# A change to a kernel

A Trainium2 kernel in raw Bass. Each change is traced through the code before it is run; then its result is given, and at the end why.

## The kernel

This version passes the check below. Parts that the changes do not touch are left out, as marked.

~~~python
from contextlib import ExitStack
import concourse.bass as bass
from concourse import mybir
P = 128
F32 = mybir.dt.float32
F32R = mybir.dt.float32r
I32 = mybir.dt.int32
ALU = mybir.AluOpType
ACT = mybir.ActivationFunctionType
AX_X = mybir.AxisListType.X
CHUNK = 512
TILES = CHUNK // P
EPS = 1e-5
RSQRT_MAGIC = 0x5F3759DF
NEWTON_STEPS = 3
def build(nc, x, Wq, Wk, Wv, Wo, Wf1, Wf2, Wg1, Wg2, norm_weight, gate_w,
          we_gate, we_up, we_down, sw_gate, sw_up, sw_down, out):
    _, TOKENS, E = x.shape
    D = Wf1.shape[1]
    HEADS = E // D
    NE, _, FD = we_gate.shape
    NX = NE + 1
    CHUNKS = TOKENS // CHUNK
    SCALE = float(D) ** -0.5
    ROWS = [(j, min(P, FD - j)) for j in range(0, FD, P)]
    NJ = len(ROWS)
# ... lines 27 to 32 stand in the diff
            return ctx.enter_context(nc.sbuf_tensor(name, shape, dt))
        def bank(name):
            return ctx.enter_context(nc.psum_tensor(name, [P, CHUNK], F32))
        def sem(name):
            return ctx.enter_context(nc.semaphore(name))
        w_out = sb("w_out", [P, E])
# ... lines 39 to 41 left out
        norm_w = sb("norm_w", [P, 1])
# ... lines 43 to 46 left out
        vrep_hi = sb("vrep_hi", [P, D, E], F32R)
        vrep_lo = sb("vrep_lo", [P, D, E], F32R)
# ... lines 49 to 52 left out
        down_hi = sb("down_hi", [P, NX, NJ, E], F32R)
        down_lo = sb("down_lo", [P, NX, NJ, E], F32R)
        ident = sb("ident", [P, P])
        head_of = sb("head_of", [P, HEADS])
# ... lines 57 to 71 stand in the diff
        k = sb("k", [P, CHUNK])
        f = sb("f", [P, CHUNK])
        g = sb("g", [P, CHUNK])
        state = sb("state", [P, 2, CHUNK])
# ... lines 76 to 78 left out
        qs_lo = sb("qs_lo", [P, 2, CHUNK], F32R)
        og = sb("og", [P, CHUNK])
        rs_rows = sb("rs_rows", [HEADS, CHUNK])
# ... lines 82 to 92 stand in the diff
        ff = sb("ff", [P, 2 * CHUNK])
        ff_hi = sb("ff_hi", [P, 2 * CHUNK], F32R)
        ff_lo = sb("ff_lo", [P, 2 * CHUNK], F32R)
        xs = sb("xs", [P, 2, CHUNK])
        xs_hi = sb("xs_hi", [P, 2, CHUNK], F32R)
        xs_lo = sb("xs_lo", [P, 2, CHUNK], F32R)
        sg = sb("sg", [P, 2, CHUNK])
        h = sb("h", [P, 2, CHUNK])
        h_hi = sb("h_hi", [P, 3, CHUNK], F32R)
        h_lo = sb("h_lo", [P, 3, CHUNK], F32R)
# ... lines 103 to 109 stand in the diff
        up_ps = [bank("up_ps0"), bank("up_ps1")]
        y_ps = bank("y_ps")
        w_ps = bank("w_ps")
        a_ps = bank("a_ps")
        o_ps = bank("o_ps")
        a_tok = a_ps[:].rearrange("p (i e) -> p i e", e=E)
        w_tok = w_ps[:].rearrange("p (i e) -> p i e", e=E)
        x_in_landed = [sem(f"x_in_landed{c}") for c in range(CHUNKS)]
        attn_w_landed = sem("attn_w_landed")
        small_w_landed = sem("small_w_landed")
        expert_landed = [sem(f"expert_landed{e}") for e in range(NX)]
        out_stored = sem("out_stored")
        pool_const = sem("pool_const")
# ... lines 123 to 129 stand in the diff
        attn_w_hi = sem("attn_w_hi")
        attn_w_ready = sem("attn_w_ready")
# ... lines 132 to 134 left out
        xn_made = sem("xn_made")
# ... lines 136 to 142 left out
        og_made = sem("og_made")
        sq_made = sem("sq_made")
        sq_summed = sem("sq_summed")
        rs_made = sem("rs_made")
        rs_turned = sem("rs_turned")
        rs_copied = sem("rs_copied")
        rs_spread = sem("rs_spread")
        on_made = sem("on_made")
        attn_projected = sem("attn_projected")
        attn_read = sem("attn_read")
        x2n_made = sem("x2n_made")
        x2_turned = sem("x2_turned")
        x2_copied = sem("x2_copied")
        x2_lo_made = sem("x2_lo_made")
        logits_made = sem("logits_made")
        z_made = sem("z_made")
        exp_made = sem("exp_made")
        cw_made = sem("cw_made")
        cw_turned = sem("cw_turned")
        cw_hi_made = sem("cw_hi_made")
        cw_lo_made = sem("cw_lo_made")
        v_spread = sem("v_spread")
        kv_made = sem("kv_made")
        scanned = sem("scanned")
# ... lines 167 to 170 left out
        qs_summed = sem("qs_summed")
        cw_spread = sem("cw_spread")
        xs_made = sem("xs_made")
        xs_hi_made = sem("xs_hi_made")
        xs_lo_made = sem("xs_lo_made")
        gate_done = sem("gate_done")
        up_done = sem("up_done")
        silu_done = sem("silu_done")
        h_made = sem("h_made")
        h_hi_made = sem("h_hi_made")
        h_lo_made = sem("h_lo_made")
        down_done = sem("down_done")
        y_copied = sem("y_copied")
# ... lines 184 to 190 stand in the diff
                eng.wait_ge(s, value)
        def cols(c):
            return bass.ds(c * CHUNK, CHUNK)
        def ff_cols(c):
            return bass.ds((c % 2) * CHUNK, CHUNK)
        def tile_of(buf, c, i):
            return buf[:, bass.ds(c * TILES + i, 1), :].squeeze(1)
        def tiles(c):
            return bass.ds(c * TILES, TILES)
        def three(out_ap, w_hi, w_lo, v_hi, v_lo, start=True, stop=True):
# ... lines 201 to 206 stand in the diff
            def load_expert(n):
                landed = expert_landed[n]
                gate, up, down = ((sw_gate, sw_up, sw_down) if n == 0
                                  else (we_gate[n - 1], we_up[n - 1], we_down[n - 1]))
                s = n % STAGE
                if n >= STAGE:
                    sp.wait_ge(expert_lo, n - STAGE + 1)
# ... lines 214 to 223 left out
            for i, w in enumerate((Wq, Wk, Wv)):
                sp.dma_start(raw_qkv[:, i, :], w).then_inc(attn_w_landed, 16)
            load_expert(0)
            for c in range(1, CHUNKS):
                sp.dma_start(x_res[:, c * TILES:(c + 1) * TILES, :],
                             x_tok[:, c * TILES:(c + 1) * TILES, :]).then_inc(x_in_landed[c], 16)
            for n in range(1, NX):
                load_expert(n)
# ... lines 232 to 238 stand in the diff
            nc.gpsimd.memset(ident[:], 0.0)
            nc.gpsimd.memset(head_of[:], 1.0)
            nc.gpsimd.memset(head_rows[:], 1.0)
# ... lines 242 to 257 left out
            nc.gpsimd.affine_select(out=pick_expert_f, in_=pick_expert_f, compare_op=ALU.not_equal,
                                    fill=1.0, base=-LO, pattern=[[-1, NE], [0, P]],
# ... lines 260 to 269 stand in the diff
                    pool.nop(nofuse=True)
                    nc.gpsimd.tensor_copy(carry[:, v:v + 1], state[:, v % 2, CHUNK - 1:CHUNK]).then_inc(carried, 1)
# ... lines 272 to 299 stand in the diff
            act.dma_start(raw_fg1[:, 1, :], Wg1).then_inc(small_w_landed, 16)
# ... lines 301 to 303 left out
            act.dma_start(norm_w[:], norm_weight.rearrange("(p a) -> p a", a=1)).then_inc(small_w_landed, 16)
# ... lines 305 to 311 stand in the diff
                    copy(xn_hi[:], a_ps[:]).then_inc(xn_hi_made, 1)
                if s == 2:
                    act.wait_ge(qk_projected, c + 1)
                    atleast(act, qs_made, D * c)
                    nc.scalar.activation(q[:], a_ps[:], ACT.Silu)
                    nc.scalar.activation(k[:], o_ps[:], ACT.Silu).then_inc(qk_made, 1)
                if s == 3:
                    act.wait_ge(fg_projected, c + 1)
                    atleast(act, og_made, c)
                    nc.scalar.activation(f[:], a_ps[:], ACT.Sigmoid)
                    nc.scalar.activation(g[:], o_ps[:], ACT.Sigmoid).then_inc(fg_made, 1)
                if 5 <= s < 5 + D:
                    v = s - 5
# ... lines 325 to 345 stand in the diff
                if s == 25:
# ... lines 347 to 410 stand in the diff
                    link(chain, c, nc.vector.tensor_tensor(t, t, mh, ALU.mult))
                    last = nc.vector.scalar_tensor_tensor(y, t, 1.5, y, ALU.add, ALU.mult)
# ... lines 413 to 444 stand in the diff
                                            ALU.subtract).then_inc(xn_lo_made, 1)
                if 4 <= s < 4 + D:
                    v = s - 4
                    if v == 0:
# ... lines 449 to 459 stand in the diff
                    nc.vector.tensor_tensor(qs[:, v % 2, :], state[:, v % 2, :], q[:], ALU.mult).then_inc(qs_made, 1)
                if s == 13:
# ... lines 462 to 526 stand in the diff
                atleast(dve, h_lo_made, STEPS * c + max(n - 1, 0))
                nc.vector.tensor_tensor(h[0:r, n % 2, :], sg[0:r, n % 2, :], up_ps[n % 2][0:r, :],
                                        ALU.mult).then_inc(h_made, 1)
# ... lines 530 to 549 stand in the diff
            vl = vrep_lo[:].rearrange("p v (h k) -> p v h k", k=D)
# ... lines 551 to 563 left out
            nc.vector.tensor_tensor(proj_lo[:, 2:4, :], fg, proj_hi[:, 2:4, :].bitcast(F32),
                                    ALU.subtract).then_inc(attn_w_ready, 1)
            nc.vector.memset(pick_v[:].bitcast(F32), 0.0).then_inc(pick_copied, 1)
            dve.wait_ge(pick_copied, 1)
            dve.wait_ge(consts_made, 1)
# ... lines 569 to 598 stand in the diff
                if s == 2:
                    pe.wait_ge(xn_lo_made, c + 1)
# ... lines 601 to 607 stand in the diff
                        pe.wait_ge(attn_w_ready, 2)
                    pe.wait_ge(qk_made, c + 1)
                    three(a_ps[:], proj_hi[:, 2, :], proj_lo[:, 2, :], xn_hi[:], xn_lo[:])
                    three(o_ps[:], proj_hi[:, 3, :], proj_lo[:, 3, :], xn_hi[:], xn_lo[:]).then_inc(fg_projected, 1)
                if 4 <= s < 4 + D:
# ... lines 613 to 667 stand in the diff
                e, j = divmod(n, NJ)
                pe.wait_ge(h_lo_made, STEPS * c + n + 1)
                if n == 0:
# ... lines 671 to 677 stand in the diff
                x_hi, x_lo = ff_hi[:, half], ff_lo[:, half]
# ... lines 679 to 692 stand in the diff
                      x_hi, x_lo).then_inc(gate_done, 1)
                if e >= 1:
                    pe.wait_ge(xs_lo_made, NE * c + e)
                    u_hi, u_lo = xs_hi[:, (e - 1) % 2, :], xs_lo[:, (e - 1) % 2, :]
                else:
                    u_hi, u_lo = x_hi, x_lo
                atleast(pe, h_made, STEPS * c + max(n - 1, 0))
                three(up_ps[n % 2][0:r, :], gu_hi[:, e, 1, row:row + r], gu_lo[:, e, 1, row:row + r],
# ... lines 701 to 714 stand in the diff
                turn(a_ps[0:D, i * E:(i + 1) * E], raw_fg1[:, i, :])
            turn(a_ps[:, 2 * E:2 * E + NE], raw_route[:], NE).then_inc(small_turned, 1)
            pe.wait_ge(small_copied, 1)
            for i in range(2):
# ... lines 719 to 734 stand in the diff
    import numpy as np
# ... lines 736 to 748 left out
~~~

## The check

Each version is built for the chip and then run in the instruction-level simulator with its race detector on. The run must end, and the outputs must be finite and agree with the reference within bounds. A version can fail by a data race, a semaphore race, a deadlock, NaN or inf, wrong values, a read of memory that it has not written, or a refusal by the build. The simulator fills memory that was never written with NaN and refuses most reads of bytes that still belong to an earlier tile.

## Change 1, to the kernel above

~~~diff
--- before.py
+++ after.py
@@ -27,6 +27,14 @@
     STEPS = NX * NJ
     LO = 32
     STAGE = 2
+    HEAD = 5
+    EARLY_AT = {0: [0, 1], 1: [2], 2: [3], 4: [4], 7: [5], 8: [6], 10: [7], 12: [8], 13: [9], 16: [10],
+                18: [11], 19: [12], 20: [13]}
+    LATE_AT = {1: [14], 2: [15], 3: [16], 5: [17], 6: [18], 8: [19], 9: [20], 11: [21], 12: [22], 15: [23],
+               17: [24], 19: [25]}
+    END_AT = {STEPS - HEAD + 1: [0], STEPS - HEAD + 2: [1], STEPS - HEAD + 3: [2], STEPS - HEAD + 4: [3]}
+    EARLY, LATE = range(0, 14), range(14, 26)
+    LATE_STEP = {stage: slot + HEAD for slot, stages in LATE_AT.items() for stage in stages}
     assert E == P and TOKENS % CHUNK == 0 and STEPS % 3 == 0 and NE % 2 == 0
     with ExitStack() as ctx:
         def sb(name, shape, dt=F32):
@@ -57,15 +65,17 @@
         head_rows = sb("head_rows", [HEADS, P])
         pick_v = sb("pick_v", [P, D, E], F32R)
         pick_expert = sb("pick_expert", [LO + NE, NE, P], F32R)
-        order = sb("order", [P, TILES, NE])
         x_res = sb("x_res", [P, TOKENS // P, E])
-        stats = sb("stats", [P, TILES, 6])
+        stats = sb("stats", [P, TOKENS // P, 6])
+        x_mom = sb("x_mom", [P, TOKENS // P, 2])
+        x_rs = sb("x_rs", [P, TOKENS // P])
         moments = sb("moments", [P, TILES, 2])
         var_eps = sb("var_eps", [P, TILES * HEADS])
         minus_half = sb("minus_half", [P, TILES * HEADS])
         rs = sb("rs", [P, TILES * HEADS])
         newton = sb("newton", [P, TILES * HEADS])
         xn = sb("xn", [P, TILES, E])
+        an = sb("an", [P, TILES, E])
         xn_hi = sb("xn_hi", [P, CHUNK], F32R)
         xn_lo = sb("xn_lo", [P, CHUNK], F32R)
         q = sb("q", [P, CHUNK])
@@ -82,11 +92,11 @@
         turns = sb("turns", [P, CHUNK])
         z = sb("z", [P, TILES, NE])
         ez = sb("ez", [P, TILES, NE])
-        prob = sb("prob", [P, TILES, NE])
-        rest = sb("rest", [P, TILES, NE])
+        prob = sb("prob", [P, TILES, 2 * NE])
+        rest = sb("rest", [P, TILES, 2 * NE])
+        best = sb("best", [P, TILES, 8])
+        keys = sb("keys", [P, TILES, 8])
         cand = sb("cand", [P, TILES, NE])
-        first = sb("first", [P, TILES, NE])
-        second = sb("second", [P, TILES, NE])
         cw = sb("cw", [P, TILES, NE])
         top = sb("top", [P, 8, TILES])
         cw_rows = sb("cw_rows", [LO + NE, 2 * CHUNK], F32R)
@@ -103,7 +113,6 @@
         y_t = sb("y_t", [P, CHUNK])
         y_stats = sb("y_stats", [P, TILES, 6])
         y_mom = sb("y_mom", [P, TILES, 2])
-        x_out = sb("x_out", [P, TILES, E])
         raw_qkv = y_t[:, 0:3 * E].rearrange("p (w e) -> p w e", w=3)
         pick_expert_f = xs[0:LO + NE].rearrange("p a b -> p (a b)").rearrange("p (e m) -> p e m", e=NE)
         gate_ps = [bank("gate_ps0"), bank("gate_ps1")]
@@ -123,7 +132,7 @@
         consts_made = sem("consts_made")
         stage_cleared = sem("stage_cleared")
         cw_cleared = sem("cw_cleared")
-        picks_made = sem("picks_made")
+        keys_made = sem("keys_made")
         small_turned = sem("small_turned")
         small_copied = sem("small_copied")
         fg_composed = sem("fg_composed")
@@ -184,7 +193,8 @@
         y_turned = sem("y_turned")
         y_read = sem("y_read")
         x_out_made = sem("x_out_made")
-        attn_chain = sem("attn_chain")
+        x_chain = sem("x_chain")
+        late_chain = sem("late_chain")
         y_chain = sem("y_chain")
         def atleast(eng, s, value):
             if not (isinstance(value, int) and value <= 0):
@@ -201,6 +211,48 @@
             nc.tensor.matmul(out_ap, w_hi, v_hi, start=start, stop=False)
             nc.tensor.matmul(out_ap, w_hi, v_lo, start=False, stop=False)
             return nc.tensor.matmul(out_ap, w_lo, v_hi, start=False, stop=stop)
+        def round_of(c, feed_forward, late, early, end):
+            for slot in range(STEPS):
+                n = slot + HEAD
+                if n < STEPS:
+                    feed_forward(n, c, late is not None)
+                else:
+                    feed_forward(n - STEPS, c + 1, late is not None)
+                for stage in EARLY_AT.get(slot, []) if early else []:
+                    early(stage, c + 2)
+                for stage in LATE_AT.get(slot, []) if late else []:
+                    late(stage, c + 1)
+                for stage in END_AT.get(slot, []):
+                    end(stage, c)
+        def program(eng, feed_forward, late, early, end, expert=None, late_counted=None):
+            split = 0
+            for stage in EARLY:
+                early(stage, 0)
+                if expert and stage in (1, 3, 11, 12):
+                    expert(split)
+                    split += 1
+            for stage in EARLY:
+                if stage + LATE[0] in LATE:
+                    late(stage + LATE[0], 0)
+                early(stage, 1)
+                if expert and stage % 2 == 1 and split < NX:
+                    expert(split)
+                    split += 1
+            if late_counted:
+                late_counted()
+            for n in range(HEAD):
+                feed_forward(n, 0, False)
+            with eng.Fori(0, CHUNKS - 2) as c:
+                round_of(c, feed_forward, late, early, end)
+            round_of(CHUNKS - 2, feed_forward, late, None, end)
+            for n in range(HEAD, STEPS):
+                feed_forward(n, CHUNKS - 1, False)
+            for n in range(2):
+                feed_forward(n, CHUNKS, False)
+            for stage in range(4):
+                end(stage, CHUNKS - 1)
+        def spread_bank(c, v):
+            return gate_ps[0] if isinstance(c, int) and c < 2 and v % 2 else a_ps
         block = ctx.enter_context(nc.Block())
         @block.sync
         def _(sp):
@@ -232,7 +284,7 @@
             out_tok = out[0].rearrange("(i p) e -> p i e", p=P)
             with sp.Fori(0, CHUNKS) as c:
                 sp.wait_ge(x_out_made, c + 1)
-                sp.dma_start(out_tok[:, tiles(c), :], x_out[:]).then_inc(out_stored, 16)
+                sp.dma_start(out_tok[:, tiles(c), :], x_res[:, tiles(c), :]).then_inc(out_stored, 16)
             sp.wait_ge(out_stored, 16 * CHUNKS)
         @block.gpsimd
         def _(pool):
@@ -260,10 +312,9 @@
                                     channel_multiplier=1).then_inc(consts_made, 1)
             nc.gpsimd.memset(raw_down[:], 0.0).then_inc(stage_cleared, 1)
             nc.gpsimd.memset(cw_rows[:].bitcast(F32), 0.0).then_inc(cw_cleared, 1)
-            for e in range(NE):
-                last = nc.gpsimd.memset(order[:, :, e:e + 1], float(NE - e))
-            last.then_inc(picks_made, 1)
-            def attention(s, c):
+            nc.gpsimd.memset(prob[:, :, NE:2 * NE], -1.0)
+            nc.gpsimd.memset(keys[:], -1.0).then_inc(keys_made, 1)
+            def early(s, c):
                 if 5 <= s < 5 + D:
                     v = s - 5
                     pool.wait_ge(scanned, D * c + v + 1)
@@ -272,28 +323,31 @@
                     pool.wait_ge(qs_hi_made, D * c + v + 1)
                     nc.gpsimd.tensor_tensor(qs_lo[:, v % 2, :], qs[:, v % 2, :], qs_hi[:, v % 2, :].bitcast(F32),
                                             ALU.subtract).then_inc(qs_lo_made, 1)
-            def split_low(n, c):
-                pool.wait_ge(h_hi_made, STEPS * c + n + 1)
-                nc.gpsimd.tensor_tensor(h_lo[:, n % 3, :], h[:, n % 2, :], h_hi[:, n % 3, :].bitcast(F32),
-                                        ALU.subtract).then_inc(h_lo_made, 1)
-            def expert_low(n):
+            def late(s, c):
+                pass
+            def end(s, c):
+                pass
+            def feed_forward(n, c, beside):
+                if isinstance(c, int) and c == CHUNKS and n == 1:
+                    return
+                if n >= 1 or not (isinstance(c, int) and c == 0):
+                    before = (n - 1) % STEPS
+                    pool.wait_ge(h_hi_made, STEPS * c + n)
+                    nc.gpsimd.tensor_tensor(h_lo[:, before % 3, :], h[:, before % 2, :],
+                                            h_hi[:, before % 3, :].bitcast(F32),
+                                            ALU.subtract).then_inc(h_lo_made, 1)
+                e, j = divmod(n, NJ)
+                if j == 1 and e < NE and not (isinstance(c, int) and c == CHUNKS):
+                    pool.wait_ge(xs_hi_made, NE * c + e + 1)
+                    nc.gpsimd.tensor_tensor(xs_lo[:, e % 2, :], xs[:, e % 2, :], xs_hi[:, e % 2, :].bitcast(F32),
+                                            ALU.subtract).then_inc(xs_lo_made, 1)
+            def expert(n):
                 pool.wait_ge(expert_hi, n + 1)
                 s = n % STAGE
                 nc.gpsimd.tensor_tensor(gu_lo[:, n], raw_gu[:, s], gu_hi[:, n].bitcast(F32), ALU.subtract)
                 nc.gpsimd.tensor_tensor(down_lo[:, n], raw_down[:, s], down_hi[:, n].bitcast(F32),
                                         ALU.subtract).then_inc(expert_lo, 1)
-            for s in range(STEPS):
-                attention(s, 0)
-                if s % 2 == 0 and s // 2 < NX:
-                    expert_low(s // 2)
-            with pool.Fori(0, CHUNKS - 1) as c:
-                for n in range(STEPS):
-                    if n >= 1:
-                        split_low(n - 1, c)
-                    attention(n, c + 1)
-                split_low(STEPS - 1, c)
-            for n in range(STEPS):
-                split_low(n, CHUNKS - 1)
+            program(pool, feed_forward, late, early, end, expert)
         @block.scalar
         def _(act):
             act.dma_start(raw_fg1[:, 0, :], Wf1).then_inc(small_w_landed, 16)
@@ -305,7 +359,7 @@
             act.dma_start(w_out[:], Wo).then_inc(small_w_landed, 16)
             def copy(dst, src):
                 return nc.scalar.activation(dst, src, ACT.Copy)
-            def attention(s, c):
+            def early(s, c):
                 if s == 1:
                     act.wait_ge(xn_turned, c + 1)
                     atleast(act, v_spread, D * c)
@@ -325,21 +379,21 @@
                     act.wait_ge(qs_made, D * c + v + 1)
                     atleast(act, qs_summed, D * c + v - 1)
                     copy(qs_hi[:, v % 2, :], qs[:, v % 2, :]).then_inc(qs_hi_made, 1)
+            def late(s, c):
                 if s == 14:
                     act.wait_ge(og_made, c + 1)
-                    atleast(act, sq_summed, c)
+                    atleast(act, logits_made, c)
                     nc.scalar.activation(turns[:], og[:], ACT.Square).then_inc(sq_made, 1)
                 if s == 15:
                     act.wait_ge(rs_turned, c + 1)
                     atleast(act, rs_spread, c)
-                    copy(rs_rows[:], a_ps[0:HEADS, :]).then_inc(rs_copied, 1)
+                    copy(rs_rows[:], w_ps[0:HEADS, :]).then_inc(rs_copied, 1)
                 if s == 21:
                     act.wait_ge(x2_turned, c + 1)
-                    atleast(act, down_done, STEPS * (c - 1))
                     half = ff_cols(c)
-                    copy(turns[:], a_ps[:])
-                    copy(ff[:, half], a_ps[:])
-                    copy(ff_hi[:, half], a_ps[:]).then_inc(x2_copied, 1)
+                    copy(turns[:], w_ps[:])
+                    copy(ff[:, half], w_ps[:])
+                    copy(ff_hi[:, half], w_ps[:]).then_inc(x2_copied, 1)
                 if s == 23:
                     act.wait_ge(z_made, c + 1)
                     nc.scalar.activation(ez[:], z[:], ACT.Exp).then_inc(exp_made, 1)
@@ -347,64 +401,50 @@
                     act.wait_ge(cw_turned, c + 1)
                     if isinstance(c, int):
                         act.wait_ge(cw_cleared, 1)
-                    copy(cw_rows[0:NE, ff_cols(c)], a_ps[0:NE, :]).then_inc(cw_hi_made, 1)
-            def high(n, c):
-                act.wait_ge(h_made, STEPS * c + n + 1)
-                atleast(act, down_done, STEPS * c + max(n - 2, 0))
-                copy(h_hi[:, n % 3, :], h[:, n % 2, :]).then_inc(h_hi_made, 1)
-            def feed_forward(n, c):
-                act.wait_ge(gate_done, STEPS * c + n + 1)
-                atleast(act, h_made, STEPS * c + max(n - 1, 0))
-                r = ROWS[n % NJ][1]
-                nc.scalar.activation(sg[0:r, n % 2, :], gate_ps[n % 2][0:r, :], ACT.Silu).then_inc(silu_done, 1)
-                if n >= 1:
-                    high(n - 1, c)
+                    copy(cw_rows[0:NE, ff_cols(c)], w_ps[0:NE, :]).then_inc(cw_hi_made, 1)
+            def feed_forward(n, c, beside):
+                if not (isinstance(c, int) and c == CHUNKS):
+                    act.wait_ge(gate_done, STEPS * c + n + 1)
+                    atleast(act, h_made, STEPS * c + max(n - 1, 0))
+                    r = ROWS[n % NJ][1]
+                    nc.scalar.activation(sg[0:r, n % 2, :], gate_ps[n % 2][0:r, :], ACT.Silu).then_inc(silu_done, 1)
+                elif n == 1:
+                    return
+                if n >= 1 or not (isinstance(c, int) and c == 0):
+                    before = (n - 1) % STEPS
+                    act.wait_ge(h_made, STEPS * c + n)
+                    atleast(act, down_done, STEPS * c + n - 3)
+                    copy(h_hi[:, before % 3, :], h[:, before % 2, :]).then_inc(h_hi_made, 1)
                 e, j = divmod(n, NJ)
                 if j == 1 and e < NE:
                     act.wait_ge(xs_made, NE * c + e + 1)
-                    atleast(act, up_done, STEPS * c + max(NJ * (e - 1) + NJ, 0) if e >= 2 else STEPS * c)
+                    atleast(act, up_done, STEPS * c + (NJ * e if e >= 2 else 0))
                     copy(xs_hi[:, e % 2, :], xs[:, e % 2, :]).then_inc(xs_hi_made, 1)
-            def feed_forward_end(c):
-                high(STEPS - 1, c)
-                act.wait_ge(down_done, STEPS * (c + 1))
-                atleast(act, y_turned, c)
-                copy(y_t[:], y_ps[:]).then_inc(y_copied, 1)
-            def expert_high(n):
+            def end(s, c):
+                if s == 0:
+                    act.wait_ge(down_done, STEPS * (c + 1))
+                    copy(y_t[:], y_ps[:]).then_inc(y_copied, 1)
+            def expert(n):
                 act.wait_ge(expert_landed[n], 64)
                 if n == 0:
                     act.wait_ge(stage_cleared, 1)
                 s = n % STAGE
                 copy(gu_hi[:, n], raw_gu[:, s])
                 copy(down_hi[:, n], raw_down[:, s]).then_inc(expert_hi, 1)
-            for s in range(STEPS):
-                attention(s, 0)
-                if s % 2 == 0 and s // 2 < NX:
-                    expert_high(s // 2)
-            with act.Fori(0, CHUNKS - 1) as c:
-                for n in range(STEPS):
-                    feed_forward(n, c)
-                    attention(n, c + 1)
-                feed_forward_end(c)
-            for n in range(STEPS):
-                feed_forward(n, CHUNKS - 1)
-            feed_forward_end(CHUNKS - 1)
+            program(act, feed_forward, late, early, end, expert)
         @block.vector
         def _(dve):
-            Y_LINKS = 3 + 2 + 3 * NEWTON_STEPS
+            Y_LINKS = 3 + 1 + 3 * NEWTON_STEPS + 1
             per_chunk = {y_chain: Y_LINKS}
             done = {}
             def link(chain, c, ins):
                 done[chain] = done.get(chain, 0) + 1
                 ins.then_inc(chain, 1)
                 dve.wait_ge(chain, c * per_chunk.get(chain, 0) + done[chain])
-            def finish(chain):
-                per_chunk[chain] = done.pop(chain)
-            def rsqrt(chain, c, n):
-                v, y, t, mh = var_eps[:, 0:n], rs[:, 0:n], newton[:, 0:n], minus_half[:, 0:n]
+            def rsqrt(chain, c, out_ap, n):
+                v, y, t, mh = var_eps[:, 0:n], out_ap, newton[:, 0:n], minus_half[:, 0:n]
                 nc.vector.tensor_scalar(mh, v, -0.5, None, ALU.mult)
-                link(chain, c, nc.vector.tensor_scalar(t.bitcast(I32), v.bitcast(I32), 1, None,
-                                                       ALU.logical_shift_right))
-                link(chain, c, nc.vector.tensor_scalar(y.bitcast(I32), t.bitcast(I32), -1.0, float(RSQRT_MAGIC),
+                link(chain, c, nc.vector.tensor_scalar(y.bitcast(I32), v.bitcast(I32), -0.5, float(RSQRT_MAGIC),
                                                        ALU.mult, ALU.add))
                 for step in range(NEWTON_STEPS):
                     link(chain, c, nc.vector.tensor_tensor(t, y, y, ALU.mult))
@@ -413,32 +453,39 @@
                     if step < NEWTON_STEPS - 1:
                         link(chain, c, last)
                 return last
-            def tile_stats(chain, c, src, st, mom, read=None):
-                for i in range(TILES):
-                    last = nc.vector.bn_stats(st[:, i, :], src(i))
+            def tile_stats(chain, c, src, mom, count=TILES):
+                for i in range(count):
+                    last = nc.vector.bn_stats(stats[:, i, :], src(i))
                 link(chain, c, last)
                 dve.nop(nofuse=True)
+                for i in range(count):
+                    last = nc.vector.bn_aggr(mom[:, i, :], stats[:, i, :])
+                link(chain, c, last)
+                link(chain, c, nc.vector.tensor_scalar(var_eps[:, 0:count], mom[:, 0:count, 1], EPS, None,
+                                                       ALU.add))
+            def normalise(dst, src, mean, rstd):
                 for i in range(TILES):
-                    last = nc.vector.bn_aggr(mom[:, i, :], st[:, i, :])
-                link(chain, c, last)
-                link(chain, c, nc.vector.tensor_scalar(var_eps[:, 0:TILES], mom[:, :, 1], EPS, None, ALU.add))
-            def normalise(dst, src, mom):
-                for i in range(TILES):
-                    last = nc.vector.tensor_scalar(dst[:, i, :], src(i), mom[:, i, 0:1], rs[:, i:i + 1],
+                    last = nc.vector.tensor_scalar(dst[:, i, :], src(i), mean(i), rstd(i),
                                                    ALU.subtract, ALU.mult)
                 return last
+            def mean(i):
+                return moments[:, i, 0:1]
+            def rstd(i):
+                return rs[:, i:i + 1]
             def spread(ap):
                 return ap.unsqueeze(2).to_broadcast([P, TILES, NE])
-            def attention(s, c):
-                def lk(ins):
-                    link(attn_chain, c, ins)
+            def early(s, c):
                 if s == 0:
-                    if isinstance(c, int):
-                        dve.wait_ge(x_in_landed[c], 16)
-                    tile_stats(attn_chain, c, lambda i: tile_of(x_res, c, i), stats, moments)
-                    lk(rsqrt(attn_chain, c, TILES))
+                    if isinstance(c, int) and c < 2:
+                        at, count = (0, TILES) if c == 0 else (TILES, TOKENS // P - TILES)
+                        for landed in x_in_landed[0:1] if c == 0 else x_in_landed[1:]:
+                            dve.wait_ge(landed, 16)
+                        tile_stats(x_chain, 0, lambda i: x_res[:, at + i, :], x_mom[:, at:at + count, :], count)
+                        link(x_chain, 0, rsqrt(x_chain, 0, x_rs[:, at:at + count], count))
                     atleast(dve, xn_turned, c)
-                    normalise(xn, lambda i: tile_of(x_res, c, i), moments).then_inc(xn_made, 1)
+                    normalise(xn, lambda i: tile_of(x_res, c, i),
+                              lambda i: x_mom[:, bass.ds(c * TILES + i, 1), 0:1].squeeze(1),
+                              lambda i: x_rs[:, bass.ds(c * TILES + i, 1)]).then_inc(xn_made, 1)
                 if s == 1:
                     dve.wait_ge(xn_hi_made, c + 1)
                     nc.vector.tensor_tensor(xn_lo[:], a_ps[:], xn_hi[:].bitcast(F32),
@@ -449,11 +496,12 @@
                         dve.wait_ge(qk_made, c + 1)
                         dve.wait_ge(fg_made, c + 1)
                     dve.wait_ge(v_spread, D * c + v + 1)
-                    nc.vector.tensor_tensor(a_ps[:], a_ps[:], k[:], ALU.mult).then_inc(kv_made, 1)
+                    kv = spread_bank(c, v)
+                    nc.vector.tensor_tensor(kv[:], kv[:], k[:], ALU.mult).then_inc(kv_made, 1)
                     dve.wait_ge(kv_made, D * c + v + 1)
                     atleast(dve, carried, D * c + v - 1)
                     first_state = 0.0 if isinstance(c, int) and c == 0 else carry[:, v:v + 1]
-                    nc.vector.tensor_tensor_scan(state[:, v % 2, :], f[:], a_ps[:], first_state,
+                    nc.vector.tensor_tensor_scan(state[:, v % 2, :], f[:], kv[:], first_state,
                                                  ALU.mult, ALU.add).then_inc(scanned, 1)
                     dve.wait_ge(scanned, D * c + v + 1)
                     atleast(dve, qs_lo_made, D * c + v - 1)
@@ -462,65 +510,69 @@
                     dve.wait_ge(qs_summed, D * c + D)
                     nc.vector.scalar_tensor_tensor(og[:], o_ps[:], SCALE, g[:], ALU.mult,
                                                    ALU.mult).then_inc(og_made, 1)
+            def late(s, c):
+                def lk(ins):
+                    link(late_chain, c, ins)
                 if s == 14:
                     dve.wait_ge(sq_summed, c + 1)
-                    lk(nc.vector.tensor_scalar(var_eps[:], a_ps[:, 0:TILES * HEADS], 1.0 / D, EPS,
+                    done[late_chain] = 0
+                    lk(nc.vector.tensor_scalar(var_eps[:], w_ps[:, 0:TILES * HEADS], 1.0 / D, EPS,
                                                ALU.mult, ALU.add))
-                    rsqrt(attn_chain, c, TILES * HEADS).then_inc(rs_made, 1)
+                    rsqrt(late_chain, c, rs[:], TILES * HEADS).then_inc(rs_made, 1)
                 if s == 16:
                     dve.wait_ge(rs_spread, c + 1)
-                    nc.vector.scalar_tensor_tensor(turns[:], og[:], norm_w[:], o_ps[:], ALU.mult,
+                    nc.vector.scalar_tensor_tensor(turns[:], og[:], norm_w[:], w_ps[:], ALU.mult,
                                                    ALU.mult).then_inc(on_made, 1)
                 if s == 17:
                     dve.wait_ge(attn_projected, c + 1)
-                    tile_stats(attn_chain, c, lambda i: a_tok[:, i, :], stats, moments)
+                    tile_stats(late_chain, c, lambda i: w_tok[:, i, :], moments)
                 if s == 18:
-                    lk(rsqrt(attn_chain, c, TILES))
-                    lk(normalise(xn, lambda i: a_tok[:, i, :], moments))
-                    lk(nc.vector.tensor_tensor(x_res[:, tiles(c), :], xn[:], x_res[:, tiles(c), :],
+                    lk(rsqrt(late_chain, c, rs[:, 0:TILES], TILES))
+                    normalise(an, lambda i: w_tok[:, i, :], mean, rstd).then_inc(attn_read, 1)
+                    dve.wait_ge(attn_read, c + 1)
+                    lk(nc.vector.tensor_tensor(x_res[:, tiles(c), :], an[:], x_res[:, tiles(c), :],
                                                ALU.add))
                 if s == 19:
-                    tile_stats(attn_chain, c, lambda i: tile_of(x_res, c, i), stats, moments)
+                    tile_stats(late_chain, c, lambda i: tile_of(x_res, c, i), moments)
                 if s == 20:
-                    lk(rsqrt(attn_chain, c, TILES))
-                    normalise(xn, lambda i: tile_of(x_res, c, i), moments).then_inc(x2n_made, 1)
+                    lk(rsqrt(late_chain, c, rs[:, 0:TILES], TILES))
+                    normalise(an, lambda i: tile_of(x_res, c, i), mean, rstd).then_inc(x2n_made, 1)
                 if s == 21:
                     dve.wait_ge(x2_copied, c + 1)
                     half = ff_cols(c)
-                    nc.vector.tensor_tensor(ff_lo[:, half], a_ps[:],
-                                            ff_hi[:, half].bitcast(F32), ALU.subtract).then_inc(x2_lo_made, 1)
+                    nc.vector.tensor_tensor(ff_lo[:, half], w_ps[:], ff_hi[:, half].bitcast(F32),
+                                            ALU.subtract).then_inc(x2_lo_made, 1)
                 if s == 22:
                     dve.wait_ge(logits_made, c + 1)
-                    logits = o_ps[:, 0:TILES * NE].rearrange("p (i e) -> p i e", e=NE)
+                    logits = w_ps[:, 0:TILES * NE].rearrange("p (i e) -> p i e", e=NE)
                     lk(nc.vector.tensor_reduce(top[:, 0, :], logits, AX_X, ALU.max))
                     nc.vector.tensor_tensor(z[:], logits, spread(top[:, 0, :]), ALU.subtract).then_inc(z_made, 1)
                 if s == 23:
                     dve.wait_ge(exp_made, c + 1)
                     lk(nc.vector.tensor_reduce(top[:, 1, :], ez[:], AX_X, ALU.add))
                     lk(nc.vector.reciprocal(top[:, 2, :], top[:, 1, :]))
-                    lk(nc.vector.tensor_tensor(prob[:], ez[:], spread(top[:, 2, :]), ALU.mult))
-                    place(lk, prob, top[:, 3, :], top[:, 4, :], first)
-                    lk(nc.vector.scalar_tensor_tensor(rest[:], first[:], -2.0, prob[:], ALU.mult, ALU.add))
+                    lk(nc.vector.tensor_tensor(prob[:, :, 0:NE], ez[:], spread(top[:, 2, :]), ALU.mult))
+                    dve.nop(nofuse=True)
+                    for i in range(TILES):
+                        last = nc.vector.max(best[:, i, :], prob[:, i, 0:NE])
+                    lk(last)
+                    nc.vector.tensor_copy(keys[:, :, 0:2], best[:, :, 0:2])
+                    lk(nc.vector.tensor_tensor(top[:, 3, :], best[:, :, 0], best[:, :, 1], ALU.add))
                 if s == 24:
-                    place(lk, rest, top[:, 5, :], top[:, 6, :], second)
-                    lk(nc.vector.tensor_tensor(cand[:], first[:], second[:], ALU.add))
-                    lk(nc.vector.tensor_tensor(cand[:], cand[:], prob[:], ALU.mult))
-                    lk(nc.vector.tensor_reduce(top[:, 7, :], cand[:], AX_X, ALU.add))
-                    lk(nc.vector.tensor_scalar(top[:, 0, :], top[:, 7, :], 1e-20, None, ALU.add))
-                    lk(nc.vector.reciprocal(top[:, 1, :], top[:, 0, :]))
-                    nc.vector.tensor_tensor(cw[:], cand[:], spread(top[:, 1, :]), ALU.mult).then_inc(cw_made, 1)
+                    for i in range(TILES):
+                        nc.vector.match_replace(rest[:, i, :], keys[:, i, :], prob[:, i, :], 0.0)
+                    lk(nc.vector.tensor_scalar(top[:, 4, :], top[:, 3, :], 1e-20, None, ALU.add))
+                    nc.vector.tensor_tensor(cand[:], prob[:, :, 0:NE], rest[:, :, 0:NE], ALU.subtract)
+                    lk(nc.vector.reciprocal(top[:, 5, :], top[:, 4, :]))
+                    nc.vector.tensor_tensor(cw[:], cand[:], spread(top[:, 5, :]), ALU.mult).then_inc(cw_made, 1)
                 if s == 25:
                     dve.wait_ge(cw_hi_made, c + 1)
-                    nc.vector.tensor_tensor(cw_rows[LO:LO + NE, ff_cols(c)], a_ps[0:NE, :],
+                    nc.vector.tensor_tensor(cw_rows[LO:LO + NE, ff_cols(c)], w_ps[0:NE, :],
                                             cw_rows[0:NE, ff_cols(c)].bitcast(F32),
                                             ALU.subtract).then_inc(cw_lo_made, 1)
-            def place(lk, values, largest, rank, mask):
-                lk(nc.vector.tensor_reduce(largest, values[:], AX_X, ALU.max))
-                lk(nc.vector.tensor_tensor(cand[:], values[:], spread(largest), ALU.is_equal))
-                lk(nc.vector.tensor_tensor(cand[:], cand[:], order[:], ALU.mult))
-                lk(nc.vector.tensor_reduce(rank, cand[:], AX_X, ALU.max))
-                lk(nc.vector.tensor_tensor(mask[:], cand[:], spread(rank), ALU.is_equal))
-            def feed_forward(n, c):
+            def feed_forward(n, c, beside):
+                if isinstance(c, int) and c == CHUNKS:
+                    return
                 r = ROWS[n % NJ][1]
                 dve.wait_ge(silu_done, STEPS * c + n + 1)
                 dve.wait_ge(up_done, STEPS * c + n + 1)
@@ -530,20 +582,22 @@
                 e, j = divmod(n, NJ)
                 if j == 0 and e < NE:
                     dve.wait_ge(cw_spread, NE * c + e + 1)
+                    atleast(dve, xs_lo_made, NE * c + e - 1)
                     nc.vector.tensor_tensor(xs[:, e % 2, :], ff[:, ff_cols(c)], w_ps[:],
                                             ALU.mult).then_inc(xs_made, 1)
-                if j == 1 and e < NE:
-                    dve.wait_ge(xs_hi_made, NE * c + e + 1)
-                    nc.vector.tensor_tensor(xs_lo[:, e % 2, :], xs[:, e % 2, :], xs_hi[:, e % 2, :].bitcast(F32),
-                                            ALU.subtract).then_inc(xs_lo_made, 1)
-            def feed_forward_end(c):
-                dve.wait_ge(y_turned, c + 1)
-                tile_stats(y_chain, c, lambda i: w_tok[:, i, :], y_stats, y_mom)
-                link(y_chain, c, rsqrt(y_chain, c, TILES))
-                atleast(dve, out_stored, 16 * c)
-                normalise(x_out, lambda i: w_tok[:, i, :], y_mom).then_inc(y_read, 1)
-                dve.wait_ge(y_read, c + 1)
-                nc.vector.tensor_tensor(x_out[:], x_out[:], x_res[:, tiles(c), :], ALU.add).then_inc(x_out_made, 1)
+            def end(s, c):
+                if s == 1:
+                    dve.wait_ge(y_turned, c + 1)
+                    done[y_chain] = 0
+                    tile_stats(y_chain, c, lambda i: a_tok[:, i, :], moments)
+                if s == 2:
+                    link(y_chain, c, rsqrt(y_chain, c, rs[:, 0:TILES], TILES))
+                if s == 3:
+                    link(y_chain, c, normalise(an, lambda i: a_tok[:, i, :], mean, rstd))
+                    nc.vector.tensor_tensor(x_res[:, tiles(c), :], an[:], x_res[:, tiles(c), :],
+                                            ALU.add).then_inc(x_out_made, 1)
+            def late_counted():
+                per_chunk[late_chain] = done[late_chain]
             dve.wait_ge(attn_w_landed, 48)
             v_cols = raw_qkv[:, 2, :].rearrange("p (h v) -> p v h", v=D).unsqueeze(3).to_broadcast([P, D, HEADS, D])
             vh = vrep_hi[:].rearrange("p v (h k) -> p v h k", k=D)
@@ -569,30 +623,16 @@
             for v in range(D):
                 nc.vector.tensor_copy(pick_v[:, v, :].rearrange("p (h w) -> p h w", w=D)[:, :, v], head_of[:])
             nc.vector.tensor_copy(pick_expert[:], pick_expert_f).then_inc(pick_copied, 1)
-            dve.wait_ge(picks_made, 1)
-            for s in range(STEPS):
-                attention(s, 0)
-            finish(attn_chain)
-            for c in range(1, CHUNKS):
-                dve.wait_ge(x_in_landed[c], 16)
-            with dve.Fori(0, CHUNKS - 1) as c:
-                for n in range(STEPS):
-                    feed_forward(n, c)
-                    attention(n, c + 1)
-                feed_forward_end(c)
-                done.clear()
-            for n in range(STEPS):
-                feed_forward(n, CHUNKS - 1)
-            feed_forward_end(CHUNKS - 1)
-            assert done[y_chain] == Y_LINKS
+            dve.wait_ge(keys_made, 1)
+            program(dve, feed_forward, late, early, end, None, late_counted)
         @block.tensor
         def _(pe):
             def turn(dst, src, rows=P):
                 return nc.tensor.transpose(dst, src, ident[0:rows, 0:rows])
-            def attention(s, c):
+            def early(s, c):
                 if s == 1:
                     pe.wait_ge(xn_made, c + 1)
-                    atleast(pe, cw_lo_made, c)
+                    atleast(pe, scanned, D * c)
                     for i in range(TILES):
                         last = turn(a_tok[:, i, :], xn[:, i, :])
                     last.then_inc(xn_turned, 1)
@@ -601,7 +641,7 @@
                     if isinstance(c, int):
                         pe.wait_ge(attn_w_ready, 1)
                     three(a_ps[:], proj_hi[:, 0, :], proj_lo[:, 0, :], xn_hi[:], xn_lo[:])
-                    atleast(pe, z_made, c)
+                    atleast(pe, og_made, c)
                     three(o_ps[:], proj_hi[:, 1, :], proj_lo[:, 1, :], xn_hi[:], xn_lo[:]).then_inc(qk_projected, 1)
                 if s == 3:
                     if isinstance(c, int):
@@ -613,55 +653,63 @@
                     v = s - 4
                     if v == 0:
                         pe.wait_ge(fg_made, c + 1)
-                    atleast(pe, scanned, D * c + v)
-                    three(a_ps[:], vrep_hi[:, v, :], vrep_lo[:, v, :], xn_hi[:], xn_lo[:]).then_inc(v_spread, 1)
+                    ring = 2 if isinstance(c, int) and c < 2 else 1
+                    atleast(pe, scanned, D * c + max(v + 1 - ring, 0))
+                    three(spread_bank(c, v)[:], vrep_hi[:, v, :], vrep_lo[:, v, :], xn_hi[:],
+                          xn_lo[:]).then_inc(v_spread, 1)
                 if 6 <= s < 6 + D:
                     v = s - 6
                     if v == 0 and isinstance(c, int):
                         pe.wait_ge(pick_copied, 2)
                     pe.wait_ge(qs_lo_made, D * c + v + 1)
                     nc.tensor.matmul(o_ps[:], pick_v[:, v, :], qs_hi[:, v % 2, :], start=(v == 0), stop=False)
-                    last = nc.tensor.matmul(o_ps[:], pick_v[:, v, :], qs_lo[:, v % 2, :], start=False,
-                                            stop=(v == D - 1))
-                    last.then_inc(qs_summed, 1)
+                    nc.tensor.matmul(o_ps[:], pick_v[:, v, :], qs_lo[:, v % 2, :], start=False,
+                                     stop=(v == D - 1)).then_inc(qs_summed, 1)
+            def late(s, c):
+                def xs_read():
+                    if not (isinstance(c, int) and c == 0):
+                        pe.wait_ge(xs_made, NE * (c - 1) + min(LATE_STEP[s] // NJ + 1, NE))
                 if s == 14:
                     pe.wait_ge(sq_made, c + 1)
-                    pe.wait_ge(scanned, D * c + D)
-                    for i in range(TILES):
-                        last = nc.tensor.matmul(a_ps[:, i * HEADS:(i + 1) * HEADS], turns[:, i * P:(i + 1) * P],
+                    xs_read()
+                    for i in range(TILES):
+                        last = nc.tensor.matmul(w_ps[:, i * HEADS:(i + 1) * HEADS], turns[:, i * P:(i + 1) * P],
                                                 head_of[:], start=True, stop=True)
                     last.then_inc(sq_summed, 1)
                 if s == 15:
                     pe.wait_ge(rs_made, c + 1)
                     for i in range(TILES):
-                        last = turn(a_ps[0:HEADS, i * P:(i + 1) * P], rs[:, i * HEADS:(i + 1) * HEADS])
+                        last = turn(w_ps[0:HEADS, i * P:(i + 1) * P], rs[:, i * HEADS:(i + 1) * HEADS])
                     last.then_inc(rs_turned, 1)
                 if s == 16:
                     pe.wait_ge(rs_copied, c + 1)
-                    pe.wait_ge(og_made, c + 1)
-                    nc.tensor.matmul(o_ps[:], head_rows[:], rs_rows[:], start=True, stop=True).then_inc(rs_spread, 1)
+                    xs_read()
+                    nc.tensor.matmul(w_ps[:], head_rows[:], rs_rows[:], start=True, stop=True).then_inc(rs_spread, 1)
                 if s == 17:
                     pe.wait_ge(on_made, c + 1)
-                    for i in range(TILES):
-                        last = nc.tensor.matmul(a_tok[:, i, :], turns[:, i * P:(i + 1) * P], w_out[:],
+                    xs_read()
+                    for i in range(TILES):
+                        last = nc.tensor.matmul(w_tok[:, i, :], turns[:, i * P:(i + 1) * P], w_out[:],
                                                 start=True, stop=True)
                     last.then_inc(attn_projected, 1)
                 if s == 21:
                     pe.wait_ge(x2n_made, c + 1)
-                    for i in range(TILES):
-                        last = turn(a_tok[:, i, :], xn[:, i, :])
+                    xs_read()
+                    for i in range(TILES):
+                        last = turn(w_tok[:, i, :], an[:, i, :])
                     last.then_inc(x2_turned, 1)
                 if s == 22:
-                    pe.wait_ge(x2_copied, c + 1)
-                    for i in range(TILES):
-                        last = nc.tensor.matmul(o_ps[:, i * NE:(i + 1) * NE], turns[:, i * P:(i + 1) * P],
+                    pe.wait_ge(x2_lo_made, c + 1)
+                    xs_read()
+                    for i in range(TILES):
+                        last = nc.tensor.matmul(w_ps[:, i * NE:(i + 1) * NE], turns[:, i * P:(i + 1) * P],
                                                 route_t[:], start=True, stop=True)
                     last.then_inc(logits_made, 1)
                 if s == 25:
                     pe.wait_ge(cw_made, c + 1)
-                    pe.wait_ge(x2_lo_made, c + 1)
-                    for i in range(TILES):
-                        last = turn(a_ps[0:NE, i * P:(i + 1) * P], cw[:, i, :])
+                    xs_read()
+                    for i in range(TILES):
+                        last = turn(w_ps[0:NE, i * P:(i + 1) * P], cw[:, i, :])
                     last.then_inc(cw_turned, 1)
             def down(n, c):
                 r = ROWS[n % NJ][1]
@@ -671,7 +719,11 @@
                     atleast(pe, y_copied, c)
                 three(y_ps[:], down_hi[0:r, e, j, :], down_lo[0:r, e, j, :], h_hi[0:r, n % 3, :],
                       h_lo[0:r, n % 3, :], start=(n == 0), stop=(n == STEPS - 1)).then_inc(down_done, 1)
-            def feed_forward(n, c):
+            bank_left = {3: on_made, 4: attn_read, 6: z_made}
+            def feed_forward(n, c, beside):
+                if isinstance(c, int) and c == CHUNKS:
+                    down(STEPS - 2 + n, c - 1)
+                    return
                 e, j = divmod(n, NJ)
                 row, r = ROWS[j]
                 half = ff_cols(c)
@@ -679,14 +731,15 @@
                 if n == 0:
                     pe.wait_ge(x2_lo_made, c + 1)
                     pe.wait_ge(cw_lo_made, c + 1)
-                    atleast(pe, y_read, c)
-                if j == 0:
+                if j == 0 and isinstance(c, int) and c == 0 or n >= HEAD and j == 0:
                     pe.wait_ge(expert_lo, e + 1)
                 if j == 0 and e < NE:
                     if e >= 1:
                         pe.wait_ge(xs_made, NE * c + e)
+                    if beside and e in bank_left:
+                        pe.wait_ge(bank_left[e], c + 2)
                     pe.nop(nofuse=True)
-                    nc.tensor.matmul(w_ps[:], pick_expert[:, e, :], cw_rows[:, ff_cols(c)],
+                    nc.tensor.matmul(w_ps[:], pick_expert[:, e, :], cw_rows[:, half],
                                      start=True, stop=True).then_inc(cw_spread, 1)
                 atleast(pe, silu_done, STEPS * c + max(n - 1, 0))
                 three(gate_ps[n % 2][0:r, :], gu_hi[:, e, 0, row:row + r], gu_lo[:, e, 0, row:row + r],
@@ -701,14 +754,15 @@
                       u_hi, u_lo).then_inc(up_done, 1)
                 if n >= 2:
                     down(n - 2, c)
-            def feed_forward_end(c):
-                down(STEPS - 2, c)
-                down(STEPS - 1, c)
-                pe.wait_ge(y_copied, c + 1)
-                pe.wait_ge(xs_made, NE * (c + 1))
-                for i in range(TILES):
-                    last = turn(w_tok[:, i, :], y_t[:, i * P:(i + 1) * P])
-                last.then_inc(y_turned, 1)
+                elif not (isinstance(c, int) and c == 0):
+                    down(STEPS - 2 + n, c - 1)
+            def end(s, c):
+                if s == 1:
+                    pe.wait_ge(y_copied, c + 1)
+                    pe.wait_ge(scanned, D * min(c + 3, CHUNKS) if isinstance(c, int) else D * (c + 3))
+                    for i in range(TILES):
+                        last = turn(a_tok[:, i, :], y_t[:, i * P:(i + 1) * P])
+                    last.then_inc(y_turned, 1)
             pe.wait_ge(small_w_landed, 16 * 7)
             pe.wait_ge(consts_made, 1)
             for i in range(2):
@@ -719,16 +773,7 @@
                 last = nc.tensor.matmul(o_ps[:, i * E:(i + 1) * E], fg1_t[:, i, :], raw_fg2[:, i, :],
                                         start=True, stop=True)
             last.then_inc(fg_composed, 1)
-            for s in range(STEPS):
-                attention(s, 0)
-            with pe.Fori(0, CHUNKS - 1) as c:
-                for n in range(STEPS):
-                    feed_forward(n, c)
-                    attention(n, c + 1)
-                feed_forward_end(c)
-            for n in range(STEPS):
-                feed_forward(n, CHUNKS - 1)
-            feed_forward_end(CHUNKS - 1)
+            program(pe, feed_forward, late, early, end)
 _INS = ["x", "Wq", "Wk", "Wv", "Wo", "Wf1", "Wf2", "Wg1", "Wg2", "norm_weight"]
 _FFN = ["gate_w", "we_gate", "we_up", "we_down", "sw_gate", "sw_up", "sw_down"]
 def kernel(**inputs):
~~~

### Trace

1. Hunks in order.
- Schedule constants: HEAD, EARLY_AT, LATE_AT, END_AT.
- Buffers: `order`, `first`, `second`, `x_out` go; `x_mom`, `x_rs`, `an`, `best`, `keys` come; `stats`, `prob`, `rest` widen.
- Semaphores: `keys_made`, `x_chain`, `late_chain`.
- `round_of`, `program`, `spread_bank` are added.
- The store reads `x_res`.
- Pool: new memsets; takes over `xs_lo`.
- ACT: late stages read `w_ps`; some waits go.
- DVE: one-op rsqrt seed, up-front x statistics, top-2 by `max` and `match_replace`, y norm on `a_ps`.
- PE: late work moves to `w_ps`, y to `a_ps`, with `bank_left` and `xs_read`.

2. Sizes. EARLY ends at 13 and og is stage 13, after `6 <= s < 6 + D`, which fits D = 8. The `[:, i, :]` slots of `best` and the old 26 stages fit NE = 8, NX = 9, NJ = 3, STEPS = 27. These are inferred from the schedule. END_AT is then slots 23..26. Slots 0..21 run n = 5..26 of chunk c, and slots 22..26 run n = 0..4 of c+1. SBUF growth is small: `an` replaces `x_out`, and about 1 KiB per partition is added elsewhere.

3. `w_ps`, a middle round. Expert spreads fall at slots 1, 4, 7, 10, 13, 16 (e = 2..7) and 22, 25 (e = 0, 1).
- Slot 1: stage 14 follows n = 6. `xs_read` waits for 8(c'-1) + 6//3 + 1, so e = 2 is consumed.
- Stage 15 waits `rs_made`, stage 16 `rs_copied`. At slot 4, e = 3 waits `on_made` at c+2, the count of late chunk c+1.
- Slot 5: stage 17 waits for e = 3 (10//3+1 = 4). Slot 7: e = 4 waits `attn_read`.
- Slot 11: stage 21 needs 6 (e = 5). Slot 12: stage 22 waits `x2_lo_made`. Slot 13: e = 6 waits `z_made`.
- Slot 19: stage 25 needs min(9, 8) = 8. Slot 22: n = 0 waits `cw_lo_made`.
Every overwrite is preceded by a wait for the last reader, so no bank conflict appears here.

4. `gate_ps[0]` in the prelude. Does PE's n = 0 gate matmul overrun DVE's scan of chunk 1, v = 7? `silu_done` gives no wait there. PE's early 13 of chunk 1 waits `qs_lo_made` 16. That comes from Pool after `qs_hi_made`, after `qs_made`, which DVE issues after `dve.wait_ge(scanned, D * c + v + 1)`. The chain closes it. Within a chunk, ring 2 waits for scanned D·c + v − 1, the previous user of the same bank; v = 1 waits D·c, covering v = 7 of the chunk before.

5. `a_ps` shared by y and early. End 1 (slot 24) waits scanned D(c+3), all of early chunk c+2, done by slot 18. The integer rounds cap it at D·CHUNKS. The next PE write is early 1 in slot 0, waiting `xn_made`, which DVE raises after end 3 has read `a_tok` and waited on `y_chain`. In the last round there is no early work. PE's last y turn waits `y_copied`, which descends from `h_made` steps that DVE issued after the previous end 3.

6. Step rings across chunks. STEPS is odd, so n = 26 and the next n = 0 both use h slot 0. DVE at n = 0 waits `h_lo_made` STEPS·c, all 27 earlier splits. Pool does split 26 inside feed_forward(0, c+1); its `h_hi` comes from ACT's feed_forward(0), which needs only gate_done for n = 0 and h_made 27(c+1). PE issues gate 0 before any wait on split 26: its down(26) is at n = 1. No cycle. `h_hi` has three slots, and the wait `STEPS * c + n - 3` is exactly the count after down n−4.

7. End and drain. ACT end 0 (slot 23) waits down_done 27(c+1); PE gave that at n = 1, slot 23. Down 0 at slot 24 waits `y_copied`. The removed `y_turned` wait: down_done is raised by PE after the earlier y turn, and the Trainium skill's TensorE page states that matmuls complete in program order, so `y_t` is safe. For c = CHUNKS, ACT and Pool do split 26 at n = 0 and return at n = 1; PE runs downs 25 and 26. Counts meet STEPS·CHUNKS.

8. `xs`. DVE writing slot e%2 waits `xs_lo_made` 8c + e − 1, that is e−2 split, which implies its high copy too. ACT writing `xs_hi` waits up_done NJ·e, after expert e−1's use of slot e−2; e < 2 waits STEPS·c. Pool follows `xs_hi_made`. PE at expert e waits `xs_lo_made` e, which Pool did at n = 3(e−1)+1. Closed.

9. `ff` and `turns`. The removed `down_done` wait in stage 21: the half was last read by PE in chunk c−2 relative to the one written, before `x2_turned`; DVE's reads precede `x2n_made`. For `turns`, stage 14 waits logits_made c, and stage 21 follows `x2_turned`, after PE's stage 17 reads.

10. DVE scratch. `stats`, `moments`, `var_eps`, `newton`, `rs`, `an` are shared by early 0, late and end. In the prelude late 14 finishes before early 0 of chunk 1 reuses `var_eps`; early 0 writes `x_rs`, so `rs` survives for PE. Late 17/18 and 19/20 have no statistics between them, and end runs at 24..26. PE's read of `rs` precedes `rs_spread`; its read of `an` precedes `x2_copied`, both waited on by DVE.

11. Chains. y: 3 from tile_stats, 1 seed, 3+3+2 Newton, 1 outer, 1 in end 3 = 14. Y_LINKS = 3+1+9+1 = 14. `late_chain` resets at stage 14 and is counted once after chunk 0; later waits use c·per_chunk + done. `x_chain` runs only for c = 0 and 1 with a running count.

12. Values. The seed is magic − v/2 in fp32; the earlier code also put the integer through fp32, and three Newton steps absorb a few dozen units in the last place. Keys are the two best plus six −1; `prob[:, :, NE:]` holds eight −1, so the spare keys hit padding. `rest` loses the two best, `cand` is exactly those, and their sum is best0 + best1. A tie of the two best has two keys and two occurrences. `keys_made` follows both memsets: each Q7 core serves its own partitions in order, and DVE waits for it. `rest` is fully written by match_replace. Statistics of x for chunks 1 and up are taken before those tiles gain a residual; all landings are waited on.

13. Operands. Is a pointer scalar at a loop-held offset, `x_rs[:, bass.ds(c * TILES + i, 1)]`, legal? The Trainium skill's VectorE page allows [P, 1] operands and names no limit on the address's origin. This stays the one question about the builder. Each DVE op has at most one PSUM tensor input (`w_ps` with `og`, `a_ps` with `k`), as the skill's PSUM page requires.

14. Weighing. No fault was met. The riskiest new access is the spread into `w_ps` between late stages, closed by `pe.wait_ge(bank_left[e], c + 2)` and `xs_read`. A pass is forecast, with residual doubt over dynamic scalar operands and a long chain of transitive orders.

Verdict before the run: it passes the check (chance of passing: 80 in 100).

### Result

The version passed the check.

## Why change 1 passed

A near version deadlocked:

~~~text
DeadlockException: Deadlock detected!
simulate(): machine quiescent with 6 timeline(s) still parked — deadlock:
  The program has branches, so an instruction said to be still to come may never run.
  Core 0: PL is stuck at I-615 (TensorTensor, kernel.py:334): h_hi_made (Sem174) is 108 and must be >= 109. Everything found on this core that adds to it has run; ACT I-1486 (Activation, kernel.py:359) is the last in program order.
  Core 0: PE is stuck at I-4799 (EventSemaphore, just after kernel.py:629): barrier_Pool_Activation_PE_DVE_SP_release (Sem97) is 0 and must be >= 1. PL I-4806 (EventSemaphore) would add 4, but comes 4 instructions after I-615, where PL is stuck.
[cut]
~~~

From that version to this one:

~~~diff
--- before.py
+++ after.py
@@ -329,4 +329,6 @@
                 pass
             def feed_forward(n, c, beside):
+                if isinstance(c, int) and c == CHUNKS and n == 1:
+                    return
                 if n >= 1 or not (isinstance(c, int) and c == 0):
                     before = (n - 1) % STEPS
~~~

The near version breaks in the drain. `program` calls `feed_forward` for n = 0 and 1 with c = `CHUNKS`, where ACT and Pool still owe only the last step's split and PE owes its last two `down` calls. The message gives `h_hi_made` 108, which fits 27 × 4: `STEPS` = 27 and four chunks, though the shapes are not printed.

At n = 0 Pool waits for `STEPS * c + n` = 108 and splits step 26. ACT makes that last high copy at its own n = 0, then leaves at `elif n == 1:` with `return`.

The near version lacks Pool's matching `if isinstance(c, int) and c == CHUNKS and n == 1:` and its `return`. Pool therefore goes on at n = 1 to `pool.wait_ge(h_hi_made, STEPS * c + n)`, which asks for 109. That is the printed stall of I-615; ACT I-1486 is the last instruction adding to the semaphore. PE waits at the closing barrier, whose release would come from Pool after I-615, so it is a consequence.

The rule comes from the code and the message: each wait that is not yet met needs an increment some engine still issues. With the return, both engines count 108 and PE's `down(STEPS - 2 + n, c - 1)` for n = 0, 1 needs `h_lo_made` 107 and 108. Both arrive. A chip run is not run.

The trace in hindsight. The forecast was right. Step 7 decided it: "ACT and Pool do split 26 at n = 0 and return at n = 1" is the exact pairing the near version lacked. Step 6 is false in "needs only gate_done for n = 0 and h_made 27(c+1)": the code also has `atleast(act, down_done, STEPS * c + n - 3)`, so in chunk c+1 `down_done` must reach 27(c+1) − 3. PE issues that `down` at n = 25 of the earlier chunk, so there is still no cycle. Step 10 is false where it lists `moments`, `rs` and `an` as shared by early 0: that stage writes `x_mom`, `x_rs` and `xn`, and shares only `stats`, `var_eps`, `newton` and `minus_half`, in the prelude; the order it argues still holds. Step 2 inferred its shapes; the message's 108 agrees with 27 steps. The pass settles step 13's doubt about loop-held scalar operands for the build and simulator, not for a chip.

To carry over. When a software pipeline shifts work across chunks and adds shortened drain calls, evaluate every engine's wait for each drain trip and compare it with the final total its producer reaches; where the producer returns early, a consumer whose wait would exceed that total must skip that wait too, or cap it at that total, as `min(c + 3, CHUNKS)` does for `scanned`.
